# A change to a kernel

A Trainium2 kernel in raw Bass. Each change is traced through the code before it is run; then its result is given, and at the end why.

## The inputs

From the reference program:

~~~python
kernel_name = 'mk_conv_preact_d2_conv_nchw256_r4_b4fd0d'
~~~

The reference program's inputs, by name, type and shape:

~~~text
x: float32 [8, 64, 24, 24]
L0_conv_w_off: float32 [128, 64, 3, 3]
L0_conv_gamma: float32 [64]
L0_conv_beta: float32 [64]
L0_conv_w_pw: float32 [64, 64]
L1_conv_w1: float32 [8, 64]
L1_conv_b1: float32 [8]
L1_conv_w2: float32 [64, 8]
L1_conv_b2: float32 [64]
~~~

## The kernel

This version passes the check below. Parts that the changes do not touch are left out, as marked.

~~~python
import concourse.bass as bass
from concourse import mybir
from contextlib import ExitStack
def deform_conv_then_covariance_attention(nc, x, w_off, gamma, beta, w_pw, w1, b1, w2, b2, out):
    f32 = mybir.dt.float32
    i32 = mybir.dt.int32
    u32 = mybir.dt.uint32
    ALU = mybir.AluOpType
    ACT = mybir.ActivationFunctionType
    AXX = mybir.AxisListType.X
    MAX = bass.bass_isa.ReduceOp.max
    P = 128
    B, C, H, W = x.shape
    HID = w1.shape[0]
    T = B // 2
    PIX = H * W
    HH = H // 2
    Q = HH * W
    GR = W + 4
    GN = GR * GR
    GW = GR * (GR + 1)
    MR, MC = HH + 2, W + 2
    NP = HH // 2
    BANK = 512
    TP = Q // 3
    UNITS = 3 * T
    MAGIC = 1.5 * 2.0 ** 23
    ITERS = 5
    EPS = 1e-5
    HALF_BITS = 0x3F000000
    STATS = 6
    EARLY = range(1, 3)
# ... lines 33 to 36 left out
    with ctx:
        def sb(name, shape, dt=f32):
            return ctx.enter_context(nc.sbuf_tensor(name, shape, dt))
        def sem(name):
            return ctx.enter_context(nc.semaphore(name))
# ... lines 42 to 60 left out
        blockones = sb("ones_per_image", [P, P])
        wst = sb("w_pw_stacked", [P, C])
        ones = sb("ones", [P, P])
        id64 = sb("ident_per_image", [P, C])
# ... lines 65 to 116 left out
        sums = sb("bn_sums", [P, 2, 2])
        mom = sb("bn_moments", [P, 2])
# ... lines 119 to 124 left out
        rsum = sb("relu_sums", [P, B])
        srn = sb("sum_rows", [B, C])
        sapart = sb("sum_rows_apart", [B, B, C])
        mc = sb("x1_mean", [P, T])
        dev2 = sb("mean_deviation_squared", [P, T])
        dprod = sb("diagonal_products", [P, T, C])
        dsum = sb("second_moments", [P, T])
        q3 = sb("gn2_moment", [P, T])
        v3 = sb("gn2_var", [P, T])
        sd3 = sb("gn2_std", [P, T])
        rhs3 = sb("rstd_diagonals_and_shares", [P, T * C + T])
        vals = sb("rstd_and_mean_offset", [P, 2, T])
        tr = sb("trace", [P, T])
        rtr = sb("one_over_trace", [P, T])
        snorm = sb("sqrt_norm", [P, T])
        S = sb("ns_s", [P, T, C])
        X = sb("ns_u_and_factor", [P, T, 1 + C])
        vv = sb("pooled", [P, 2, T])
        hd = sb("hidden", [HID, 2, T])
        att = sb("attention", [P, T])
        ar = sb("attention_rstd", [P, T])
        s1 = sb("out_scale", [P, T])
        c1 = sb("out_shift", [P, T])
        yo = sb("result", [P, B, Q])
        gmap_d = nc.dram_tensor("gmap_scratch", [B * C, GN], f32).ap()
        off_d = nc.dram_tensor("offset_scratch", [P * B * Q, 2], f32).ap()
        off_dv = off_d.rearrange("(p b q) k -> p b (q k)", p=P, b=B)
        ps = ctx.enter_context(nc.psum_tensor("ps", [P, 8, BANK], f32))
        pstat = ps[:, 4, :]
        NS_BANK = (2, 6, 7, 3)
        Q_DVE, Q_ACT = (0, 2), (1, 3)
        XT_BANK = (0, 1, 2, 3, 5, 6)
        XT_ACT = (1, 3, 5)
        NAT_BANK = (5, 0, 1)
        pcov = ps[:, 7, 0:T * C].rearrange("p (t c) -> p t c", c=C)
        prow = ps[:, 3, 0:T * C].rearrange("p (t c) -> p t c", c=C)
        ptrace = ps[:, 3, T * C:T * C + T]
        places = pstat[:, 224:224 + Q]
        x_in = [sem(f"x_tile_in_{t}") for t in range(T)]
        w_in = sem("w_off_in")
        small_in = sem("small_inputs_in")
        wpn_zero = sem("w_pw_zeroed")
        pool_steps = sem("pool_steps")
        dve_steps = sem("dve_steps")
        act_steps = sem("act_steps")
        consts = sem("constants_ready")
# ... lines 171 to 203 left out
        late_steps = sem("dve_late_steps")
# ... lines 205 to 213 left out
        sums_ok = sem("bn_sums_ready")
# ... lines 215 to 217 left out
        rows_ok = sem("gather_rows_ready")
        slot_map_in = sem("slot_map_in")
        slot_off_in = sem("slot_offset_in")
        place_const_ok = sem("first_slot_place_constants_ready")
        place_steps = sem("first_slot_place_steps")
        place_ok = sem("first_slot_place_ready")
        slot_rc_ok = sem("first_slot_row_col_ready")
        tents_ok = sem("first_slot_tents_ready")
        weights_ok = sem("first_slot_weights_ready")
        bn_mv = sem("bn_moments_ready")
        bn_ps = sem("bn_channel_in_psum")
        bn_v = sem("bn_var_ready")
        bn_sd = sem("bn_std_ready")
        bn_ok = sem("bn_scale_ready")
        halfs_ok = sem("sum_of_halves_ready")
        xc_ok = sem("x_centered")
        xr_ok = sem("relu_out_ready")
        wst_ok = sem("w_pw_stacked_ready")
        pw_ok = sem("x1_t_in_psum")
        xt_act = sem("x1_t_copied_by_act")
        xt_dve = sem("x1_t_copied_by_dve")
        rs_ok = sem("relu_sums_ready")
        sums_ps = sem("x1_sums_in_psum")
        apart_ok = sem("sum_rows_apart_ready")
        mc_ok = sem("x1_mean_ready")
        gm_ps = sem("group_mean_in_psum")
        dev_ok = sem("mean_deviation_ready")
        cov_ps = sem("cov_in_psum")
        gn2_q = sem("gn2_moment_ready")
        gn2_vps = sem("gn2_var_in_psum")
        gn2_sd = sem("gn2_std_ready")
        rhs3_ok = sem("rstd_diagonals_ready")
        row_ps = sem("rstd_rows_in_psum")
        rtr_ok = sem("traces_ready")
        nat_ps = sem("x1_in_psum")
        nat_ok = sem("x1_ready")
        sn_ok = sem("sqrt_norm_ready")
        first_s_ok = sem("ns_first_s_ready")
        t_ok = sem("ns_factor_ready")
        q_ps = sem("ns_factor_squared_in_psum")
        q_ok = [sem(f"ns_factor_squared_ready_{k}") for k in range(2)]
        s_ps = sem("ns_next_s_in_psum")
        s_ok = sem("ns_next_s_ready")
# ... lines 261 to 271 left out
        class Steps:
            def __init__(self, eng, s, base=0, carrier=None):
                self.eng, self.s, self.base, self.n, self.carrier = eng, s, base, 0, carrier
            def then(self, ins):
                self.n = self.n + 1
                ins.then_inc(self.s, 1)
            def wait(self):
                self.eng.wait_ge(self.s, self.base + self.n)
                if self.carrier is not None:
                    self.eng.sem_inc(self.carrier, 1)
            def link(self, ins):
                self.then(ins)
                self.wait()
        def interior(b, p0, r0, c0):
            return gmap[p0:p0 + C, b, 0:GN].rearrange("p (r k) -> p r k", k=GR)[:, r0:r0 + H, c0:c0 + W]
        def conv_window(image_map, first, pairs):
            win = image_map[:, first:first + 2 * GR * pairs].rearrange("p (m k) -> p m k", k=2 * GR)
            return win[:, :, 0:2 * (GR - 2)].rearrange("p m (a k) -> p m a k", a=2)[:, :, :, 0:W]
        def windows(ap, n, step):
            return bass.AP(ap.tensor, ap.offset, [list(ap.ap[0]), [step, n]] + [list(d) for d in ap.ap[1:]])
        def level(t):
            return ps[:, NS_BANK[t], 0:1 + C]
        def rows(ap):
            return ap.rearrange("p (r k) -> p r k", k=W)
        def rows3(ap):
            return ap.rearrange("p d (r k) -> p d r k", k=W)
        chans, place, in_seven, image_row, offset_row, code = (found[:, j:j + 1] for j in range(6))
        in_half, first_row, at_W, row_bias, column_bias = (slp[:, 0:1], slp[:, 1:2], slp[:, 2:3], place_const[:, 0:1],
                                                           place_const[:, 1:2])
        magic, minus_magic, minus_two = (place_const[:, j:j + 1] for j in range(2, 5))
        def x_unit(u, first, cols):
            at = 2 * P * (u % 2) + first
            return ps[0:TP, XT_BANK[u // 2], at:at + cols]
        def xt_group(g):
            return xt[:, 2 * g:2 * g + 2].rearrange("p u h c -> p (u h c)"), ps[0:TP, XT_BANK[g], 0:4 * P]
# ... lines 307 to 309 left out
        def _(sp):
# ... lines 311 to 314 left out
            def copy_half_map(b):
                for hh in range(2):
                    first = GR * (1 + HH * hh) + 1
                    sp.dma_start(hmap[C * hh:C * hh + C, b].rearrange("p r k -> p (r k)"),
                                 gmap[0:C, b, first:first + MR * GR]).then_inc(half_map_in[b], 16)
            def save_map(b):
                sp.dma_start(gmap_d[bass.ds(b * C, C), :], gmap[0:C, b, 0:GN]).then_inc(gmap_saved, 16)
            def save_offsets(b):
                sp.wait_ge(off_ok, b + 1)
                sp.dma_start(off_dv[:, b, :], off[:, b].rearrange("p q k -> p (q k)")).then_inc(off_saved, 16)
# ... lines 325 to 345 left out
        def _(pool):
            steps = Steps(pool, pool_steps)
            nc.gpsimd.memset(gmap[:, :, 0:2 * GR + 2], 0.0).then_inc(maps_zero, 1)
            nc.gpsimd.memset(gmap[:, :, (H + 1) * GR + 2:GW], 0.0).then_inc(maps_zero, 1)
            nc.gpsimd.memset(windows(gmap[:, :, 3 * GR - 2:3 * GR + 2], H - 1, GR), 0.0).then_inc(maps_zero, 1)
            whole = dict(allow_small_or_imprecise_dtypes=True)
            steps.link(nc.gpsimd.iota(iotaq[:], [[1, B * Q]], base=0, channel_multiplier=0, **whole))
# ... lines 353 to 366 left out
            for hh in range(2):
                half = slice(C * hh, C * hh + C)
                pool.dma_start(wpn[half, half], w_pw).then_inc(small_in, 16)
                pool.dma_start(w1n[:, hh, :], w1).then_inc(small_in, 16)
                pool.dma_start(w2n[half, :], w2).then_inc(small_in, 16)
                pool.dma_start(gb[half, 0:1], gamma.rearrange("(c k) -> c k", k=1)).then_inc(small_in, 16)
# ... lines 373 to 381 left out
            def gather_map():
                nc.gpsimd.indirect_dma_start(slm[:].rearrange("p r k -> p (r k)"), None, gmap_d,
                                             bass.IndirectOffsetOnAxis(gidx[:, 1:2], 0)).then_inc(slot_map_in, 16)
            def gather_offset():
                nc.gpsimd.indirect_dma_start(slo[:], None, off_d, bass.IndirectOffsetOnAxis(gidx[:, 0:1], 0)
                                             ).then_inc(slot_off_in, 16)
# ... lines 388 to 411 left out
        def _(act):
            for par in range(2):
                act.dma_start(wn[C * par:C * par + C, :], w_off_rows[par]).then_inc(w_in, 16)
            def gn1_std(g, t0, t1):
                act.wait_ge(gn1_v, g)
                nc.scalar.activation(v1[:, t0:t1], v1[:, t0:t1], ACT.Sqrt, bias=eps[:]).then_inc(gn1_sd, 1)
            def normalised(b):
                t, src = b // 2, slice(C * (b % 2), C * (b % 2) + C)
                full = xp_[src, t, :].rearrange("p (r k) -> p r k", k=W)
                return full, dict(func=ACT.Identity, bias=nb1[src, t:t + 1], scale=r1[src, t:t + 1])
            def fill_gmap(b):
                if b == 0:
                    act.wait_ge(maps_zero, 3)
                full, gn = normalised(b)
                nc.scalar.activation(interior(b, 0, 2, 2), full, **gn).then_inc(gm_ok, 1)
            def left_differences(b, par):
                act.wait_ge(dx_ok, b + 1)
                if b >= 2:
                    act.wait_ge(image_done, b)
                nc.scalar.copy(rows3(hrow[:, par]), windows(dx[:, par, 0:HH, 0:W], 3, MC - 1)).then_inc(left_ok, 1)
                if b >= 2:
                    act.wait_ge(along, 4 * (b - 2) + 4)
                nc.scalar.copy(rows(mrow[:, par]), hmap[:, b, 0:HH, 1:1 + W]).then_inc(above_ok, 1)
            def positive_parts(b, par):
                act.wait_ge(conv_ok, b + 1)
                if b >= 2:
                    act.wait_ge(chosen, 2 * (b - 2) + 2)
                kq = ps[:, 2 * par:2 * par + 2, 0:Q].rearrange("p a (m k) -> p k a m", k=2)
                nc.scalar.activation(pos[:, par].rearrange("p k (a m) -> p k a m", a=2), kq,
                                     ACT.Relu).then_inc(pos_ok, 1)
            def save_offsets(b, par):
                flat = off[:, b].rearrange("p q k -> p (q k)")
                nc.scalar.copy(flat.rearrange("p (k n) -> p k n", k=2),
                               ps[:, 2 * par:2 * par + 2, 0:Q]).then_inc(off_ok, 1)
            def abs_parts(b, par):
                act.wait_ge(off_ok, b + 1)
                if b >= 2:
                    act.wait_ge(across, 2 * (b - 2) + 2)
                nc.scalar.activation(ab[:, par], off[:, b].rearrange("p q k -> p k q"), ACT.Abs).then_inc(abs_ok, 1)
            def far_mask(b):
                act.wait_ge(far_ok, b + 1)
                nc.scalar.activation(mask[:, b], far[:, b], ACT.Relu, bias=neg1[:],
                                     accum_out=excess[:, b:b + 1]).then_inc(mask_ok, 1)
            gn1_std(1, 0, 1)
            act.wait_ge(wtrans, 1)
            nc.scalar.copy(wt[:, 0:2, :].rearrange("p a n -> p (a n)"), ps[:, 5, 0:2 * P]).then_inc(pairs_ok, 1)
            act.wait_ge(gn1_ok, 1)
            fill_gmap(0)
            fill_gmap(1)
            act.wait_ge(wtrans, 2)
            nc.scalar.copy(wt[:, 3:6, :].rearrange("p a n -> p (a n)"), ps[:, 6, 0:3 * P]).then_inc(singles_ok, 1)
            for b in range(B):
                if b == 0:
# ... lines 465 to 488 left out
            nc.scalar.copy(w1t[:], ps[:, 7, P:P + HID])
            nc.scalar.copy(w2t[:], ps[0:HID, 7, 2 * P:3 * P]).then_inc(wready, 1)
            nc.scalar.activation(xmean[:], mv1[:, :, 0], ACT.Identity, scale=-1.0).then_inc(act_steps, 1)
            act.wait_ge(act_steps, 1)
            def center_x(t):
                nc.scalar.activation(xp_[:, t], xp_[:, t], ACT.Identity, bias=xmean[:, t:t + 1]).then_inc(xc_ok, 1)
            for t in range(2):
                center_x(t)
            act.wait_ge(places_ps, 1)
            act.wait_ge(rows_ok, 1)
            nc.scalar.activation(xr[:, 0], places, ACT.Sign, accum_out=counts[:, 1:2])
            nc.scalar.activation(xr[:, 1], mask[:, B - 1], ACT.Sign, accum_out=counts[:, 2:3]).then_inc(counts_ok, 1)
            act.wait_ge(place_const_ok, 5)
            slot_steps = Steps(act, place_steps)
# ... lines 503 to 506 left out
            nc.scalar.activation(slrc[:, 1:2], slrc[:, 0:1], ACT.Identity, bias=at_W,
                                 scale=-float(W)).then_inc(place_ok, 1)
            act.wait_ge(counts_ps, 1)
            nc.scalar.activation(mostrow[:], ps[0:1, 7, 0:P], ACT.Relu, bias=minus_two[0:1],
                                 accum_out=most[:]).then_inc(most_ok, 1)
            def sum_of_squares(g, b0, b1):
                act.wait_ge(zeroed, g + 1)
                nc.scalar.activation(x1[:, b0:b1], xd[:, b0:b1], ACT.Square,
                                     accum_out=sums[:, g, 1:2]).then_inc(sums_ok, 1)
            sum_of_squares(0, 0, STATS)
            center_x(2)
            act.wait_ge(positions_ok, 1)
            act.wait_ge(slot_rc_ok, 1)
            for k in range(2):
                last = nc.scalar.activation(stent[:, k], iotag[:], ACT.Abs, bias=slrc[:, k:k + 1], scale=-1.0)
            last.then_inc(act_steps, 1)
            act.wait_ge(act_steps, 2)
            nc.scalar.activation(stent[:], stent[:], ACT.Relu, bias=1.0, scale=-1.0).then_inc(tents_ok, 1)
            center_x(3)
            sum_of_squares(1, STATS, B)
            act.wait_ge(bn_v, 1)
            nc.scalar.activation(bnv[:, 0:1], bnv[:, 0:1], ACT.Sqrt, bias=eps[:], scale=-1.0).then_inc(bn_sd, 1)
            act.wait_ge(bn_ok, 1)
            for n, (b0, b1) in enumerate(((0, 1), (1, 2), (2, 4), (4, 6), (6, 8))):
                act.wait_ge(slot_put, n + 1)
                nc.scalar.activation(xr[:, b0:b1, :], xd[:, b0:b1, :], ACT.Relu, bias=bnv[:, 3:4],
                                     scale=bnv[:, 1:2]).then_inc(xr_ok, 1)
            for g in XT_ACT:
                act.wait_ge(pw_ok, g + 1)
                nc.scalar.copy(*xt_group(g)).then_inc(xt_act, 1)
            def copy_natural(j):
                act.wait_ge(nat_ps, j + 1)
                nc.scalar.activation(x1[:, j], ps[:, NAT_BANK[j % 3], 0:Q], ACT.Identity,
                                     bias=mv1[:, j // 2, 0:1]).then_inc(nat_ok, 1)
            for j in range(2):
                copy_natural(j)
            act.wait_ge(gn2_vps, 1)
            nc.scalar.activation(sd3[:], pstat[:, 48:48 + T], ACT.Sqrt, bias=eps[:], scale=0.5).then_inc(gn2_sd, 1)
            for j in range(2, 4):
                copy_natural(j)
            act.wait_ge(rtr_ok, 1)
            nc.scalar.activation(snorm[:], tr[:], ACT.Sqrt, scale=1.0 / PIX).then_inc(sn_ok, 1)
            nc.scalar.preload_act_table(ACT.Sigmoid)
            for k in range(ITERS - 1):
                for n, t in enumerate(Q_ACT):
                    act.wait_ge(q_ps, T * k + t + 1)
                    nc.scalar.copy(X[:, t], level(t)).then_inc(q_ok[1], 1)
                if k < ITERS - 2:
                    for t in range(T):
                        act.wait_ge(t_ok, T * (k + 1) + t + 1)
                        if k == 0:
                            act.wait_ge(u_ok, t + 1)
                        nc.scalar.copy(S[:, t], level(t)[:, 1:1 + C]).then_inc(s_ok, 1)
                if k in (1, 2):
                    copy_natural(3 + k)
            copy_natural(6)
            act.wait_ge(hid_ps, 1)
            nc.scalar.activation(hd[:], pstat[0:HID, 256:256 + B].rearrange("p (a n) -> p a n", a=2), ACT.Relu,
                                 bias=b1s[:]).then_inc(hid_ok, 1)
            copy_natural(7)
            act.wait_ge(att_ps, 1)
            nc.scalar.activation(att[:], pstat[:, 320:320 + T], ACT.Sigmoid, bias=b2s[:]).then_inc(att_ok, 1)
            act.wait_ge(out_scale_ok, 1)
            act.wait_ge(nat_ok, B)
            for y, x_now, t in ((yot[:, 1], x1t[:, 1], 1), (yo[:, B - 1], x1[:, B - 1], T - 1)):
                nc.scalar.activation(y, x_now, ACT.Identity, bias=c1[:, t:t + 1],
                                     scale=s1[:, t:t + 1]).then_inc(yo_ok[1], 1)
        @block.tensor
        def _(pe):
            mm = nc.tensor.matmul
            def stay_busy(n, bank):
                for _ in range(n):
                    mm(ps[:, bank, 0:P], ident[:], ident[:], start=True, stop=True)
            def gn1_group(g, t0, t1):
                pe.wait_ge(gn1_mv, g)
                n = 2 * (t1 - t0)
                rhs = mv1[:, t0:t1, :].rearrange("p t k -> p (t k)")
                mm(pstat[:, 2 * t0:2 * t0 + n], pairm[:], rhs, start=True, stop=True).then_inc(gn1_ps, 1)
            pe.wait_ge(ones_ok, 1)
            for n in (2, 2, 2, 2, 1):
# ... lines 587 to 592 left out
            def tap_to(rows, bank, at, k):
                return mm(ps[rows, bank, P * at:P * at + P], taps[:, k, :], ident[:], start=True, stop=True)
# ... lines 595 to 600 left out
            def conv(b, par, between=None):
# ... lines 602 to 604 left out
                else:
                    pe.wait_ge(first_shift_ok, 1)
                    pe.wait_ge(pairs_ok, 2)
                def tile(par_out, chunk, rows, slot, first, start, stop):
                    out = slice(C * par_out, C * par_out + C)
                    at = first + 2 * GR * (NP * chunk + 1 - par_out)
                    return mm(ps[out, 2 * par + chunk, 0:Q], wt[rows, slot, out], conv_window(gmap[rows, b], at, NP),
                              start=start, stop=stop)
# ... lines 613 to 632 left out
            nc.tensor.transpose(ps[:, 7, P:P + HID], w1n[:].rearrange("p a n -> p (a n)"), ident[0:HID, 0:HID])
            nc.tensor.transpose(ps[0:HID, 7, 2 * P:3 * P], w2n[:], ident[:]).then_inc(wtrans, 1)
            def start_unit(u):
                t, k = divmod(u, 3)
                pe.wait_ge(xc_ok, t + 1)
                for hh in range(2):
                    at = Q * hh + TP * k
                    mm(x_unit(u, P * hh, P), xp_[:, t, at:at + TP], ident[:], start=(u % 2 == 0 and hh == 0), stop=False)
            def finish_group(g):
                units = range(2 * g, 2 * g + 2)
                for u, par in [(u, par) for par in range(2) for u in units] if g == 0 else [
                        (u, par) for u in units for par in range(2)]:
                    t, k = divmod(u, 3)
                    pe.wait_ge(xr_ok, t + 2 if t else par + 1)
                    out = x_unit(u, 0, 2 * P).rearrange("p (h a c) -> p a h c", h=2, a=2)[:, par]
                    last = mm(out, xr[:, 2 * t + par, TP * k:TP * k + TP], wpt[:], start=False,
                              stop=(u % 2 == 1 and par == 1))
                last.then_inc(pw_ok, 1)
# ... lines 651 to 667 left out
            pe.wait_ge(bn_mv, 1)
            mm(pstat[:, 32:34], halfs[:], mom[:], start=True, stop=True).then_inc(bn_ps, 1)
            stay_busy(9, 7)
            def covariance(t):
                group = (3 * t + 2) // 2
                pe.wait_ge(xt_act, sum(g <= group for g in XT_ACT))
                pe.wait_ge(xt_dve, sum(g <= group for g in range(len(XT_BANK)) if g not in XT_ACT))
                for k in range(3):
                    for hh in range(2):
                        for par in range(2):
                            m = xt[:, 3 * t + k, hh, C * par:C * par + C]
                            last = mm(pcov[C * par:C * par + C, t], m, m, start=(t == 0 and k == 0 and hh == 0),
                                      stop=(t == T - 1 and k == 2 and hh == 1))
                return last
            def remove_means(t):
                pe.wait_ge(apart_ok, 1)
                for par in range(2):
                    mm(pcov[C * par:C * par + C, t], sapart[:, 2 * t + par], srn[:], start=False, stop=False)
            def natural(j, pieces=range(3)):
                if j >= 3:
                    pe.wait_ge(nat_ok, j - 2)
                t, hh = divmod(j, 2)
                for k in pieces:
                    last = nc.tensor.transpose(ps[:, NAT_BANK[j % 3], TP * k:TP * k + TP], xt[:, 3 * t + k, hh],
                                               ident[0:TP, 0:TP])
                if k == 2:
                    last.then_inc(nat_ps, 1)
# ... lines 695 to 701 left out
            pe.wait_ge(rs_ok, T)
            mm(pstat[0:B, 64:64 + C], rsum[:], wst[:], start=True, stop=True)
            for par in range(2):
                last = mm(pstat[C * par:C * par + C, 52:52 + T], wst[:], rsum[:, par:B:2], start=True, stop=True)
            last.then_inc(sums_ps, 1)
            finish_group(5)
            covariance(2)
            pe.wait_ge(mc_ok, 1)
            mm(pstat[:, 56:56 + T], pairm[:], mc[:], start=True, stop=True).then_inc(gm_ps, 1)
            for t in range(T):
                remove_means(t)
            covariance(3).then_inc(cov_ps, 1)
            natural(0)
            natural(1)
            stay_busy(2, 2)
            pe.wait_ge(gn2_q, 1)
            mm(pstat[:, 48:48 + T], pairm[:], q3[:], start=True, stop=True).then_inc(gn2_vps, 1)
            natural(2)
            natural(3)
            stay_busy(3, 2)
            pe.wait_ge(rhs3_ok, 1)
            mm(ps[:, 3, 0:T * C + T], blockones[:], rhs3[:], start=True, stop=True).then_inc(row_ps, 1)
            natural(4)
            natural(5)
            stay_busy(3, 2)
            factor, square, with_u = X[:, :, 1:1 + C], X[:, :, 1:1 + C], X[:]
            def products(t, out, left, right):
                for par in range(2):
                    h = slice(C * par, C * par + C)
                    last = mm(out[h], left[h, t], right[h, t], start=True, stop=True)
                return last
            for k in range(ITERS - 1):
                for t in range(T):
                    pe.wait_ge(t_ok, T * k + t + 1)
                    if k == 1:
                        pe.wait_ge(u_ok, t + 1)
                    if k:
                        pe.wait_ge(s_ok, T * (k - 1) + t + 1)
                    products(t, level(t), factor, with_u).then_inc(q_ps, 1)
                for t in range(T):
                    pe.wait_ge(q_ok[t % 2], 2 * k + t // 2 + 1)
                    if k:
                        products(t, level(t)[:, 1:1 + C], S, square).then_inc(s_ps, 1)
                    else:
# ... lines 746 to 756 left out
            mm(pstat[0:HID, 256:256 + B], w1t[:], vv[:].rearrange("p a n -> p (a n)"), start=True,
               stop=True).then_inc(hid_ps, 1)
            natural(7, range(2, 3))
            pe.wait_ge(hid_ok, 1)
# ... lines 761 to 765 left out
        def _(dve):
            v = nc.vector
            steps = Steps(dve, dve_steps)
            link, then, wait = steps.link, steps.then, steps.wait
            v.memset(ones[:], 1.0).then_inc(ones_ok, 1)
            for j in range(32):
# ... lines 772 to 774 left out
            then(v.memset(ident[:], 0.0))
            wait()
            link(v.transpose(lanet[:], lane[:]))
            for q in range(0, P, 32):
# ... lines 779 to 781 left out
            def later_constants():
                v.memset(wpn[:], 0.0).then_inc(wpn_zero, 1)
                v.memset(vv[:], 0.0)
                v.memset(X[:, :, 0:1], 1.0)
                v.memset(zero[:], 0.0)
                v.memset(neg1[:], -1.0).then_inc(image_done, 1)
            def over(m, k):
                g = m[:].rearrange("p (g k) -> p g k", k=k)
                return [g[:, :, j:j + 1].broadcast_to([P, P // k, k]) for j in range(k)]
            dve.wait_ge(consts, 1)
            v.tensor_tensor(pairm[:].rearrange("p (g k) -> p g k", k=2), *over(ident, 2), ALU.add).then_inc(mats, 1)
            def sum_of_halves():
                idh = ident[:].rearrange("p (h c) -> p h c", h=2)
                h0, h1 = (idh[:, j:j + 1, :].broadcast_to([P, 2, C]) for j in range(2))
                v.tensor_tensor(halfs[:].rearrange("p (h c) -> p h c", h=2), h0, h1, ALU.add).then_inc(halfs_ok, 1)
            def late_constants():
                link(v.tensor_tensor(id64[:], ident[:, 0:C], ident[:, C:P], ALU.add))
                then(v.tensor_scalar(id15[:], id64[:], 1.5, None, ALU.mult))
                dve.wait_ge(wready, 1)
                v.tensor_tensor(wst[:], wpt[:, 0:C], wpt[:, C:P], ALU.add).then_inc(wst_ok, 1)
            def gn1_mean_var(t0, t1):
                for t in range(t0, t1):
                    dve.wait_ge(x_in[t], 16)
                    for k in range(2):
                        then(v.bn_stats(st1[:, t, k, :], xp_[:, t, Q * k:Q * k + Q]))
                wait()
                for t in range(t0, t1):
                    last = v.bn_aggr(mv1[:, t, :], st1[:, t].rearrange("p a n -> p (a n)"))
                last.then_inc(gn1_mv, 1)
            def gn1_scale(g, t0, t1):
                dve.wait_ge(gn1_ps, g)
                view = pstat[:, 0:2 * T].rearrange("p (t k) -> p t k", t=T)[:, t0:t1, :]
                dev = dev1[:, t0:t1]
                link(v.scalar_tensor_tensor(dev, view[:, :, 0], -0.5, mv1[:, t0:t1, 0], ALU.mult, ALU.add))
                link(v.tensor_tensor(dev, dev, dev, ALU.mult))
                v.scalar_tensor_tensor(v1[:, t0:t1], view[:, :, 1], 0.5, dev, ALU.mult, ALU.add).then_inc(gn1_v, 1)
                dve.wait_ge(gn1_sd, g)
                link(v.reciprocal(r1[:, t0:t1], v1[:, t0:t1]))
                v.scalar_tensor_tensor(nb1[:, t0:t1], view[:, :, 0], -0.5, r1[:, t0:t1], ALU.mult,
                                       ALU.mult).then_inc(gn1_ok, 1)
# ... lines 822 to 832 left out
            def differences(b, par):
                dve.wait_ge(half_map_in[b], 32)
                v.tensor_tensor(dx[:, par], hmap[:, b, :, 1:MC], hmap[:, b, :, 0:MC - 1],
                                ALU.subtract).then_inc(dx_ok, 1)
# ... lines 837 to 842 left out
                def largest_offset():
                    dve.wait_ge(abs_ok, b + 1)
                    v.tensor_tensor(far[:, b], ab[:, par, 0], ab[:, par, 1], ALU.max).then_inc(far_ok, 1)
# ... lines 846 to 881 left out
            def early_image(b, par):
# ... lines 883 to 900 left out
                dve.wait_ge(off_ok, b + 1)
                v.tensor_tensor(h[:, 0:2], h[:, 0:2], windows(off[:, b, :, 1], 2, 0), ALU.mult).then_inc(along, 1)
                dve.wait_ge(abs_ok, b + 1)
                v.tensor_tensor(far[:, b], ab[:, par, 0], ab[:, par, 1], ALU.max).then_inc(far_ok, 1)
# ... lines 905 to 909 left out
            def zero_far(g, b0, b1):
                v.scalar_tensor_tensor(xd[:, b0:b1], mask[:, b0:b1], 0.0, xd[:, b0:b1], ALU.is_equal, ALU.mult,
                                       accum_out=sums[:, g, 0:1]).then_inc(zeroed, 1)
            def locate_slot():
                dve.wait_ge(positions_ok, 1)
# ... lines 915 to 947 left out
            v.tensor_tensor(sw[:], stent[:, 0, :].unsqueeze(2).broadcast_to([P, H, W]),
                            stent[:, 1:2, :].broadcast_to([P, H, W]), ALU.mult).then_inc(weights_ok, 1)
            dve.wait_ge(most_ok, 1)
            more = v.value_load(most[0:1, :].bitcast(i32))
# ... lines 952 to 956 left out
            def find_slot(steps):
                link, then = steps.link, steps.then
                for dst, by, mark in ((row, W, then), (img, Q, link)):
                    mark(v.tensor_scalar(dst, at, 1.0 / by, 0.5 / by - 0.5, ALU.mult, ALU.add))
                for dst, mark in ((row, then), (img, link)):
                    mark(v.tensor_scalar(dst, dst, MAGIC, MAGIC, ALU.add, ALU.subtract))
                v.scalar_tensor_tensor(gidx[:, 0:1], at, 1.0, f_row0[:], ALU.add, ALU.add)
                v.scalar_tensor_tensor(gidx[:, 1:2], img, float(C), chan[:], ALU.mult, ALU.add).then_inc(rows_ok, 1)
                then(v.tensor_scalar(maskf, iotaf, at, None, ALU.is_equal))
                then(v.scalar_tensor_tensor(slr[:, 0:1], img, -float(HH), row, ALU.mult, ALU.add))
                link(v.scalar_tensor_tensor(slr[:, 1:2], row, -float(W), at, ALU.mult, ALU.add))
                link(v.tensor_tensor(slr[:], slr[:], rowcol0[:], ALU.add))
# ... lines 969 to 981 left out
                link(v.tensor_tensor(inner, inner, tent[:, 1:2, :].broadcast_to([P, H, W]), ALU.mult))
                link(v.reduce_sum(slrow[:], inner, AXX))
                link(v.scalar_tensor_tensor(spare[:, 0:W], slrow[:], 1.0, tent[:, 0, :], ALU.mult, ALU.mult,
                                            accum_out=slval[:]))
            with v.If(more > HALF_BITS):
                first = Steps(dve, after_steps)
                dve.wait_ge(slot_map_in, 16)
                dve.wait_ge(slot_rc_ok, 1)
                dve.wait_ge(sums_ok, 2)
                yof = yo[:].rearrange("p b q -> p (b q)")
                first.link(v.tensor_scalar(yof, farf, 1.0, None, ALU.is_gt))
                v.reduce_sum(count[:], yof, AXX).then_inc(count_ok, 1)
                dve.wait_ge(rounds_max_ok, 1)
                v.tensor_copy(mosti[:], rounds_max[:]).then_inc(rounds_ok, 1)
                dve.wait_ge(rounds_ok, 1)
                rounds = v.value_load(mosti[0:1, :])
                with v.Fori(0, rounds) as n:
                    PER = 21
                    again = Steps(dve, loop_steps, n * PER, carrier=dve_held)
# ... lines 1001 to 1004 left out
                    again.then(v.copy_predicated(farf, maskf.bitcast(i32), neg1[:].broadcast_to([P, B * Q])))
                    sample_slot(n + 2, again)
                    again.link(v.copy_predicated(xdf, maskf.bitcast(i32), slval[:].broadcast_to([P, B * Q])))
                    assert again.n == PER, again.n
                first.then(v.memset(maskf, 0.0))
                first.then(v.memset(counts[:, 0:1], 0.0))
                first.then(v.memset(sums[:, 1], 0.0))
                first.then(v.reduce_sum(sums[:, 0, 0:1], xdf, AXX))
                first.link(v.scalar_tensor_tensor(yof, xdf, 1.0, xdf, ALU.mult, ALU.mult, accum_out=sums[:, 0, 1:2]))
            late = Steps(dve, late_steps)
            link, then, wait = late.link, late.then, late.wait
            dve.wait_ge(sums_ok, 2)
            then(v.tensor_tensor(mom[:], sums[:, 0], sums[:, 1], ALU.add))
            dve.wait_ge(slot_map_in, 16)
            dve.wait_ge(counts_ok, 1)
            dve.wait_ge(weights_ok, 1)
            link(v.scalar_tensor_tensor(rows(yo[:, 0:2].rearrange("p b q -> p (b q)")), slm[:, 2:2 + H, 2:2 + W],
                                        counts[:, 0:1], sw[:], ALU.mult, ALU.mult, accum_out=slval[:]))
            v.tensor_tensor(mom[:, 0:1], mom[:, 0:1], slval[:], ALU.add)
            v.scalar_tensor_tensor(mom[:, 1:2], slval[:], slval[:], mom[:, 1:2], ALU.mult, ALU.add).then_inc(bn_mv, 1)
            def put_slot(b0, b1):
                v.copy_predicated(xd[:, b0:b1].rearrange("p b q -> p (b q)"),
                                  mask[:, b0:b1].rearrange("p b q -> p (b q)").bitcast(i32),
                                  slval[:].broadcast_to([P, (b1 - b0) * Q])).then_inc(slot_put, 1)
            put_slot(0, 1)
            dve.wait_ge(bn_ps, 1)
            link(v.tensor_scalar(g2[:], pstat[:, 32:34], -0.5 / (B * Q), None, ALU.mult))
            v.scalar_tensor_tensor(bnv[:, 0:1], g2[:, 0:1], g2[:, 0:1], g2[:, 1:2], ALU.mult,
# ... lines 1033 to 1038 left out
            for b in range(2, B, 2):
                put_slot(b, b + 2)
            def copy_group(g):
                dve.wait_ge(pw_ok, g + 1)
                v.tensor_copy(*xt_group(g)).then_inc(xt_dve, 1)
            def relu_sums(j):
                dve.wait_ge(xr_ok, j + 2)
                v.reduce_sum(rsum[:, 2 * j:2 * j + 2], xr[:, 2 * j:2 * j + 2], AXX).then_inc(rs_ok, 1)
            copy_group(0)
            relu_sums(0)
            relu_sums(1)
            copy_group(2)
            relu_sums(2)
            late_constants()
            relu_sums(3)
            copy_group(4)
            dve.wait_ge(sums_ps, 1)
            srow = pstat[0:B, 64:64 + C]
            v.tensor_scalar(srn[:], srow, -1.0 / PIX, None, ALU.mult)
            v.tensor_tensor(sapart[:], windows(srow, B, 0), ident[0:B, 0:B].unsqueeze(2).broadcast_to([B, B, C]),
                            ALU.mult).then_inc(apart_ok, 1)
            link(v.scalar_tensor_tensor(mc[:], pstat[:, 52:52 + T], 1.0 / PIX, mv1[:, :, 0], ALU.mult, ALU.add))
            dve.sem_inc(mc_ok, 1)
            dve.wait_ge(gm_ps, 1)
            gm2 = pstat[:, 56:56 + T]
            then(v.scalar_tensor_tensor(vals[:, 1], gm2, -0.5, mv1[:, :, 0], ALU.mult, ALU.add))
            link(v.scalar_tensor_tensor(mc[:], gm2, -0.5, mc[:], ALU.mult, ALU.add))
            then(v.tensor_tensor(dev2[:], mc[:], mc[:], ALU.mult))
            dve.wait_ge(cov_ps, 1)
            link(v.tensor_tensor(dprod[:], pcov, windows(id64[:], T, 0), ALU.mult))
            link(v.reduce_sum(dsum[:], dprod[:], AXX))
            v.scalar_tensor_tensor(q3[:], dsum[:], 1.0 / PIX, dev2[:], ALU.mult, ALU.add).then_inc(gn2_q, 1)
            dve.wait_ge(gn2_vps, 1)
            dve.wait_ge(gn2_sd, 1)
            link(v.reciprocal(vals[:, 0], sd3[:]))
            then(v.tensor_tensor(rhs3[:, 0:T * C].rearrange("p (t c) -> p t c", c=C), windows(id64[:], T, 0),
                                 vals[:, 0].unsqueeze(2).broadcast_to([P, T, C]), ALU.mult))
            link(v.tensor_tensor(v3[:], vals[:, 0], vals[:, 0], ALU.mult))
            v.tensor_tensor(rhs3[:, T * C:T * C + T], dsum[:], v3[:], ALU.mult).then_inc(rhs3_ok, 1)
            then(v.tensor_tensor(dprod[:], pcov, vals[:, 0].unsqueeze(2).broadcast_to([P, T, C]), ALU.mult))
            dve.wait_ge(row_ps, 1)
            then(v.reciprocal(rtr[:], ptrace))
            v.tensor_copy(tr[:], ptrace).then_inc(rtr_ok, 1)
            wait()
            def first_s(t):
                v.scalar_tensor_tensor(S[:, t], dprod[:, t], rtr[:, t:t + 1], prow[:, t], ALU.mult,
                                       ALU.mult).then_inc(first_s_ok, 1)
            def first_factor(t):
                dve.wait_ge(first_s_ok, t + 1)
                v.scalar_tensor_tensor(X[:, t, 1:1 + C], S[:, t], -0.5, id15[:], ALU.mult, ALU.add).then_inc(t_ok, 1)
            first_s(0)
            for t in range(1, T):
                first_s(t)
                first_factor(t - 1)
            first_factor(T - 1)
            for k in range(ITERS - 1):
# ... lines 1095 to 1097 left out
                for t in range(T):
# ... lines 1099 to 1101 left out
                    if k == 0:
                        v.tensor_copy(X[:, t, 0:1], level(t)[:, 0:1]).then_inc(u_ok, 1)
            v.tensor_tensor(rstd_offset[:], vals[:, 1], mv1[:, :, 0], ALU.subtract).then_inc(rstd_offset_ok, 1)
            dve.wait_ge(rstd_offset_ok, 1)
            v.tensor_tensor(rstd_offset[:], rstd_offset[:], vals[:, 0], ALU.mult).then_inc(rstd_offset_ok, 1)
            dve.wait_ge(vec_ps, 1)
            dve.wait_ge(sn_ok, 1)
            for par in range(2):
                h = slice(C * par, C * par + C)
# ... lines 1111 to 1117 left out
            then(v.tensor_tensor(c1[:], att[:], rstd_offset[:], ALU.mult))
            wait()
            v.tensor_scalar(s1[:], ar[:], 1.0, None, ALU.add).then_inc(out_scale_ok, 1)
            dve.wait_ge(out_scale_ok, 1)
            for y, x_now, t in ((yot[:, 0], x1t[:, 0], 0), (yot[:, 2], x1t[:, 2], 2), (yo[:, B - 2], x1[:, B - 2], 3)):
                v.tensor_scalar(y, x_now, s1[:, t:t + 1], c1[:, t:t + 1], ALU.mult, ALU.add).then_inc(yo_ok[0], 1)
_INS = ['x', 'L0_conv_w_off', 'L0_conv_gamma', 'L0_conv_beta', 'L0_conv_w_pw',
        'L1_conv_w1', 'L1_conv_b1', 'L1_conv_w2', 'L1_conv_b2']
_OUTS = [((8, 64, 24, 24), 'float32')]
def kernel(**inputs):
# ... lines 1128 to 1133 left out
    for name in _INS:
        a = _np.ascontiguousarray(inputs[name])
        arrays[f"in_{name}_dram"] = a
        args.append(nc.dram_tensor(f"in_{name}_dram", a.shape, _mybir.dt.from_np(a.dtype), kind="ExternalInput").ap())
    for i, (shape, dtype) in enumerate(_OUTS):
        dt = _mybir.dt.from_np(_np.dtype(dtype))
        args.append(nc.dram_tensor(f"out_{i}_dram", shape, dt, kind="ExternalOutput").ap())
# ... lines 1141 to 1144 left out
~~~

## The check

Each version is built for the chip and then run in the instruction-level simulator with its race detector on. The run must end, and the outputs must be finite and agree with the reference within bounds. A version can fail by a data race, a semaphore race, a deadlock, NaN or inf, wrong values, a read of memory that it has not written, or a refusal by the build. The simulator fills memory that was never written with NaN and refuses most reads of bytes that still belong to an earlier tile.

## Change 1, to the kernel above

~~~diff
--- before.py
+++ after.py
@@ -132,9 +132,11 @@
         q3 = sb("gn2_moment", [P, T])
         v3 = sb("gn2_var", [P, T])
         sd3 = sb("gn2_std", [P, T])
-        rhs3 = sb("rstd_diagonals_and_shares", [P, T * C + T])
+        rhs3 = sb("rstd_diagonals", [P, T, C])
+        share = sb("trace_shares", [P, T])
+        srt = sb("rstd_over_trace", [P, T])
+        covs = sb("cov", [P, T, C])
         vals = sb("rstd_and_mean_offset", [P, 2, T])
-        tr = sb("trace", [P, T])
         rtr = sb("one_over_trace", [P, T])
         snorm = sb("sqrt_norm", [P, T])
         S = sb("ns_s", [P, T, C])
@@ -151,14 +153,14 @@
         off_dv = off_d.rearrange("(p b q) k -> p b (q k)", p=P, b=B)
         ps = ctx.enter_context(nc.psum_tensor("ps", [P, 8, BANK], f32))
         pstat = ps[:, 4, :]
-        NS_BANK = (2, 6, 7, 3)
+        NS_BANK = (2, 7, 6, 3)
         Q_DVE, Q_ACT = (0, 2), (1, 3)
         XT_BANK = (0, 1, 2, 3, 5, 6)
-        XT_ACT = (1, 3, 5)
+        XT_ACT = (2, 4, 5)
         NAT_BANK = (5, 0, 1)
         pcov = ps[:, 7, 0:T * C].rearrange("p (t c) -> p t c", c=C)
-        prow = ps[:, 3, 0:T * C].rearrange("p (t c) -> p t c", c=C)
-        ptrace = ps[:, 3, T * C:T * C + T]
+        ptrace = pstat[:, 60:60 + T]
+        ROW_BANK = (2, 3)
         places = pstat[:, 224:224 + Q]
         x_in = [sem(f"x_tile_in_{t}") for t in range(T)]
         w_in = sem("w_off_in")
@@ -224,6 +226,7 @@
         slot_rc_ok = sem("first_slot_row_col_ready")
         tents_ok = sem("first_slot_tents_ready")
         weights_ok = sem("first_slot_weights_ready")
+        mom_ok = sem("bn_moments_without_slot_ready")
         bn_mv = sem("bn_moments_ready")
         bn_ps = sem("bn_channel_in_psum")
         bn_v = sem("bn_var_ready")
@@ -242,13 +245,17 @@
         mc_ok = sem("x1_mean_ready")
         gm_ps = sem("group_mean_in_psum")
         dev_ok = sem("mean_deviation_ready")
+        first_cov_ps = sem("cov_of_three_pairs_in_psum")
         cov_ps = sem("cov_in_psum")
+        products_ok = sem("diagonal_products_ready")
+        cov_ok = sem("cov_in_sbuf")
+        share_ok = sem("trace_shares_ready")
+        trace_ps = sem("traces_in_psum")
         gn2_q = sem("gn2_moment_ready")
         gn2_vps = sem("gn2_var_in_psum")
         gn2_sd = sem("gn2_std_ready")
         rhs3_ok = sem("rstd_diagonals_ready")
         row_ps = sem("rstd_rows_in_psum")
-        rtr_ok = sem("traces_ready")
         nat_ps = sem("x1_in_psum")
         nat_ok = sem("x1_ready")
         sn_ok = sem("sqrt_norm_ready")
@@ -291,6 +298,12 @@
             return bass.AP(ap.tensor, ap.offset, [list(ap.ap[0]), [step, n]] + [list(d) for d in ap.ap[1:]])
         def level(t):
             return ps[:, NS_BANK[t], 0:1 + C]
+        def cov_of(t):
+            return pcov[:, t] if t < T - 1 else ps[:, 6, 0:C]
+        def row_pair(k):
+            return ps[:, ROW_BANK[k], 0:2 * C]
+        def row_of(t):
+            return row_pair(t // 2)[:, C * (t % 2):C * (t % 2) + C]
         def rows(ap):
             return ap.rearrange("p (r k) -> p r k", k=W)
         def rows3(ap):
@@ -524,6 +537,10 @@
             nc.scalar.activation(stent[:], stent[:], ACT.Relu, bias=1.0, scale=-1.0).then_inc(tents_ok, 1)
             center_x(3)
             sum_of_squares(1, STATS, B)
+            act.wait_ge(sums_ok, 2)
+            for k in range(2):
+                nc.scalar.activation(mom[:, k:k + 1], sums[:, 1, k:k + 1], ACT.Identity,
+                                     bias=sums[:, 0, k:k + 1]).then_inc(mom_ok, 1)
             act.wait_ge(bn_v, 1)
             nc.scalar.activation(bnv[:, 0:1], bnv[:, 0:1], ACT.Sqrt, bias=eps[:], scale=-1.0).then_inc(bn_sd, 1)
             act.wait_ge(bn_ok, 1)
@@ -538,14 +555,17 @@
                 act.wait_ge(nat_ps, j + 1)
                 nc.scalar.activation(x1[:, j], ps[:, NAT_BANK[j % 3], 0:Q], ACT.Identity,
                                      bias=mv1[:, j // 2, 0:1]).then_inc(nat_ok, 1)
-            for j in range(2):
-                copy_natural(j)
+            act.wait_ge(products_ok, 1)
+            nc.scalar.copy(covs[:, 0:T - 1], pcov[:, 0:T - 1]).then_inc(cov_ok, 1)
+            act.wait_ge(products_ok, 2)
+            nc.scalar.copy(covs[:, T - 1], cov_of(T - 1)).then_inc(cov_ok, 1)
+            copy_natural(0)
             act.wait_ge(gn2_vps, 1)
             nc.scalar.activation(sd3[:], pstat[:, 48:48 + T], ACT.Sqrt, bias=eps[:], scale=0.5).then_inc(gn2_sd, 1)
-            for j in range(2, 4):
+            for j in range(1, 4):
                 copy_natural(j)
-            act.wait_ge(rtr_ok, 1)
-            nc.scalar.activation(snorm[:], tr[:], ACT.Sqrt, scale=1.0 / PIX).then_inc(sn_ok, 1)
+            act.wait_ge(trace_ps, 1)
+            nc.scalar.activation(snorm[:], ptrace, ACT.Sqrt, scale=1.0 / PIX).then_inc(sn_ok, 1)
             nc.scalar.preload_act_table(ACT.Sigmoid)
             for k in range(ITERS - 1):
                 for n, t in enumerate(Q_ACT):
@@ -676,13 +696,17 @@
                     for hh in range(2):
                         for par in range(2):
                             m = xt[:, 3 * t + k, hh, C * par:C * par + C]
-                            last = mm(pcov[C * par:C * par + C, t], m, m, start=(t == 0 and k == 0 and hh == 0),
+                            last = mm(cov_of(t)[C * par:C * par + C], m, m, start=(t == 0 and k == 0 and hh == 0),
                                       stop=(t == T - 1 and k == 2 and hh == 1))
                 return last
             def remove_means(t):
                 pe.wait_ge(apart_ok, 1)
+                if t == T - 1:
+                    pe.wait_ge(xt_act, len(XT_ACT))
                 for par in range(2):
-                    mm(pcov[C * par:C * par + C, t], sapart[:, 2 * t + par], srn[:], start=False, stop=False)
+                    last = mm(cov_of(t)[C * par:C * par + C], sapart[:, 2 * t + par], srn[:], start=(t == T - 1),
+                              stop=(t == T - 2))
+                return last
             def natural(j, pieces=range(3)):
                 if j >= 3:
                     pe.wait_ge(nat_ok, j - 2)
@@ -708,22 +732,25 @@
             covariance(2)
             pe.wait_ge(mc_ok, 1)
             mm(pstat[:, 56:56 + T], pairm[:], mc[:], start=True, stop=True).then_inc(gm_ps, 1)
-            for t in range(T):
-                remove_means(t)
+            for t in range(T - 1):
+                last = remove_means(t)
+            last.then_inc(first_cov_ps, 1)
+            remove_means(T - 1)
             covariance(3).then_inc(cov_ps, 1)
             natural(0)
             natural(1)
-            stay_busy(2, 2)
             pe.wait_ge(gn2_q, 1)
             mm(pstat[:, 48:48 + T], pairm[:], q3[:], start=True, stop=True).then_inc(gn2_vps, 1)
             natural(2)
             natural(3)
-            stay_busy(3, 2)
-            pe.wait_ge(rhs3_ok, 1)
-            mm(ps[:, 3, 0:T * C + T], blockones[:], rhs3[:], start=True, stop=True).then_inc(row_ps, 1)
+            pe.wait_ge(share_ok, 1)
+            mm(ptrace, blockones[:], share[:], start=True, stop=True).then_inc(trace_ps, 1)
+            for k in range(2):
+                pe.wait_ge(rhs3_ok, k + 1)
+                mm(row_pair(k), blockones[:], rhs3[:, 2 * k:2 * k + 2].rearrange("p t c -> p (t c)"), start=True,
+                   stop=True).then_inc(row_ps, 1)
             natural(4)
             natural(5)
-            stay_busy(3, 2)
             factor, square, with_u = X[:, :, 1:1 + C], X[:, :, 1:1 + C], X[:]
             def products(t, out, left, right):
                 for par in range(2):
@@ -733,6 +760,8 @@
             for k in range(ITERS - 1):
                 for t in range(T):
                     pe.wait_ge(t_ok, T * k + t + 1)
+                    if k == 0:
+                        pe.wait_ge(first_s_ok, min(t + 2, T))
                     if k == 1:
                         pe.wait_ge(u_ok, t + 1)
                     if k:
@@ -988,6 +1017,7 @@
                 dve.wait_ge(slot_map_in, 16)
                 dve.wait_ge(slot_rc_ok, 1)
                 dve.wait_ge(sums_ok, 2)
+                dve.wait_ge(mom_ok, 2)
                 yof = yo[:].rearrange("p b q -> p (b q)")
                 first.link(v.tensor_scalar(yof, farf, 1.0, None, ALU.is_gt))
                 v.reduce_sum(count[:], yof, AXX).then_inc(count_ok, 1)
@@ -1011,15 +1041,15 @@
                 first.then(v.memset(sums[:, 1], 0.0))
                 first.then(v.reduce_sum(sums[:, 0, 0:1], xdf, AXX))
                 first.link(v.scalar_tensor_tensor(yof, xdf, 1.0, xdf, ALU.mult, ALU.mult, accum_out=sums[:, 0, 1:2]))
+                first.link(v.tensor_tensor(mom[:], sums[:, 0], sums[:, 1], ALU.add))
             late = Steps(dve, late_steps)
             link, then, wait = late.link, late.then, late.wait
-            dve.wait_ge(sums_ok, 2)
-            then(v.tensor_tensor(mom[:], sums[:, 0], sums[:, 1], ALU.add))
             dve.wait_ge(slot_map_in, 16)
             dve.wait_ge(counts_ok, 1)
             dve.wait_ge(weights_ok, 1)
             link(v.scalar_tensor_tensor(rows(yo[:, 0:2].rearrange("p b q -> p (b q)")), slm[:, 2:2 + H, 2:2 + W],
                                         counts[:, 0:1], sw[:], ALU.mult, ALU.mult, accum_out=slval[:]))
+            dve.wait_ge(mom_ok, 2)
             v.tensor_tensor(mom[:, 0:1], mom[:, 0:1], slval[:], ALU.add)
             v.scalar_tensor_tensor(mom[:, 1:2], slval[:], slval[:], mom[:, 1:2], ALU.mult, ALU.add).then_inc(bn_mv, 1)
             def put_slot(b0, b1):
@@ -1045,13 +1075,12 @@
                 dve.wait_ge(xr_ok, j + 2)
                 v.reduce_sum(rsum[:, 2 * j:2 * j + 2], xr[:, 2 * j:2 * j + 2], AXX).then_inc(rs_ok, 1)
             copy_group(0)
-            relu_sums(0)
-            relu_sums(1)
-            copy_group(2)
-            relu_sums(2)
+            copy_group(1)
+            for j in range(3):
+                relu_sums(j)
             late_constants()
             relu_sums(3)
-            copy_group(4)
+            copy_group(3)
             dve.wait_ge(sums_ps, 1)
             srow = pstat[0:B, 64:64 + C]
             v.tensor_scalar(srn[:], srow, -1.0 / PIX, None, ALU.mult)
@@ -1064,24 +1093,33 @@
             then(v.scalar_tensor_tensor(vals[:, 1], gm2, -0.5, mv1[:, :, 0], ALU.mult, ALU.add))
             link(v.scalar_tensor_tensor(mc[:], gm2, -0.5, mc[:], ALU.mult, ALU.add))
             then(v.tensor_tensor(dev2[:], mc[:], mc[:], ALU.mult))
+            dve.wait_ge(first_cov_ps, 1)
+            v.tensor_tensor(dprod[:, 0:T - 1], pcov[:, 0:T - 1], windows(id64[:], T - 1, 0),
+                            ALU.mult).then_inc(products_ok, 1)
+            dve.wait_ge(products_ok, 1)
+            v.reduce_sum(dsum[:, 0:T - 1], dprod[:, 0:T - 1], AXX)
             dve.wait_ge(cov_ps, 1)
-            link(v.tensor_tensor(dprod[:], pcov, windows(id64[:], T, 0), ALU.mult))
-            link(v.reduce_sum(dsum[:], dprod[:], AXX))
+            v.scalar_tensor_tensor(dprod[:, T - 1], cov_of(T - 1), 1.0, id64[:], ALU.mult, ALU.mult,
+                                   accum_out=dsum[:, T - 1:T]).then_inc(products_ok, 1)
+            dve.wait_ge(products_ok, 2)
             v.scalar_tensor_tensor(q3[:], dsum[:], 1.0 / PIX, dev2[:], ALU.mult, ALU.add).then_inc(gn2_q, 1)
             dve.wait_ge(gn2_vps, 1)
+            link(v.tensor_scalar(v3[:], pstat[:, 48:48 + T], 0.5, EPS, ALU.mult, ALU.add))
+            then(v.reciprocal(v3[:], v3[:]))
             dve.wait_ge(gn2_sd, 1)
             link(v.reciprocal(vals[:, 0], sd3[:]))
-            then(v.tensor_tensor(rhs3[:, 0:T * C].rearrange("p (t c) -> p t c", c=C), windows(id64[:], T, 0),
-                                 vals[:, 0].unsqueeze(2).broadcast_to([P, T, C]), ALU.mult))
-            link(v.tensor_tensor(v3[:], vals[:, 0], vals[:, 0], ALU.mult))
-            v.tensor_tensor(rhs3[:, T * C:T * C + T], dsum[:], v3[:], ALU.mult).then_inc(rhs3_ok, 1)
-            then(v.tensor_tensor(dprod[:], pcov, vals[:, 0].unsqueeze(2).broadcast_to([P, T, C]), ALU.mult))
-            dve.wait_ge(row_ps, 1)
-            then(v.reciprocal(rtr[:], ptrace))
-            v.tensor_copy(tr[:], ptrace).then_inc(rtr_ok, 1)
-            wait()
+            v.tensor_tensor(share[:], dsum[:], v3[:], ALU.mult).then_inc(share_ok, 1)
+            for k in range(2):
+                pair = slice(2 * k, 2 * k + 2)
+                v.tensor_tensor(rhs3[:, pair], windows(id64[:], 2, 0),
+                                vals[:, 0, pair].unsqueeze(2).broadcast_to([P, 2, C]), ALU.mult).then_inc(rhs3_ok, 1)
+            dve.wait_ge(trace_ps, 1)
+            link(v.reciprocal(rtr[:], ptrace))
+            link(v.tensor_tensor(srt[:], rtr[:], vals[:, 0], ALU.mult))
             def first_s(t):
-                v.scalar_tensor_tensor(S[:, t], dprod[:, t], rtr[:, t:t + 1], prow[:, t], ALU.mult,
+                dve.wait_ge(cov_ok, 1 + t // (T - 1))
+                dve.wait_ge(row_ps, t // 2 + 1)
+                v.scalar_tensor_tensor(S[:, t], covs[:, t], srt[:, t:t + 1], row_of(t), ALU.mult,
                                        ALU.mult).then_inc(first_s_ok, 1)
             def first_factor(t):
                 dve.wait_ge(first_s_ok, t + 1)
~~~

### Trace

1. Hunks in order.
 - SBUF: `rhs3` becomes [P,T,C]; `share`, `srt`, `covs` are new; `tr` goes.
 - PSUM: `NS_BANK` (2,7,6,3); `XT_ACT` (2,4,5); `prow` goes; `ptrace` moves from bank 3 to bank 4 columns 60:64; `ROW_BANK` (2,3).
 - Semaphores: `mom_ok`, `first_cov_ps`, `products_ok`, `cov_ok`, `share_ok`, `trace_ps` added; `rtr_ok` removed.
 - Helpers `cov_of` (t=3 in bank 6), `row_pair`, `row_of`.
 - ACT: `mom` sums; `covs` copies; natural copies reordered; `snorm` reads `ptrace`.
 - PE: covariance split over banks 7 and 6; `stay_busy` calls removed; trace and row matmuls split; a `first_s_ok` wait.
 - DVE: wait in the If, `mom` moved, copy groups 0, 1, 3, new diagonal/trace chain.

2. `mom`. ACT executes `act.wait_ge(sums_ok, 2)`, so its own two `sums[:, g, 1]` writes are complete. `sums[:, g, 0]` came from DVE under `zeroed`, which ACT waited for at 1 and 2. Two Identity activations with [P,1] bias give sums1 + sums0; `mom_ok` ends at 2. In the If, DVE waits `mom_ok` 2 before `memset(sums[:, 1])`, then recomputes `mom` with `first.link`. On the other path, `dve.wait_ge(mom_ok, 2)` precedes both `mom` updates and `put_slot(0, 1)`, so the lost `sums_ok` wait on that path is covered, the overwrite of `xd` included.

3. Copy groups. ACT now does 2, 4, 5 in that order, DVE 0, 1, 3. `covariance(0)`: group 1, xt_act ≥ 0, xt_dve ≥ 2. `covariance(1)`: group 2, 1 and 2. `covariance(2)`: group 4, 2 and 3. `covariance(3)`: group 5, 3 and 3. Each count covers the needed groups. A wait for 0 is met at once.

4. Could this deadlock? PE waits `rs_ok` 4 before `finish_group(5)`. DVE reaches `relu_sums(3)` after groups 0 and 1 only; `copy_group(3)` needs pw_ok 4. The PE order in 695-701 is left out, so only printed dependencies are closed; no printed wait points backwards.

5. Bank 6. Group 5 occupied it; `remove_means(3)` waits `xt_act` 3 before writing `cov_of(3)`. Its start=True goes to partitions 0-63 and 64-127, separate quadrants, so neither clears the other. `covariance(3)` then adds with start=False. Bank 7 starts at t=0, and t=1,2 find clear bits in other columns. Accumulation is right.

6. Does `first_cov_ps` cover all three pairs? It sits on the last matmul of `remove_means(2)`, and the Trainium skill's TensorE page says matmuls complete in program order. DVE reads bank 7, PE goes on in bank 6. ACT reads bank 7 only after `products_ok` 1, bank 6 only after 2: the two readers are separated.

7. `dsum`. `reduce_sum` writes columns 0:3 without an increment; the following `scalar_tensor_tensor` writes column 3 and raises `products_ok` to 2. VectorE is strict FIFO, and the wait at 2 precedes `q3`. `dev2`, written earlier, is covered too. `id64` was linked in `late_constants`.

8. Algebra. v3 = 1/(0.5·var+EPS) replaces rstd², and `share` = dsum·v3. `srt` = rstd/trace; S = cov·srt·row, as before. `srt`, `rtr` and `vals` are linked before use. `rhs3` halves are [P,2,C], flattened to 128 columns for `row_pair`. Each stt has one PSUM input.

9. Reuse by the iteration. t=0 writes bank 2, where rows 0 and 1 lie: `first_s_ok` 2. t=1 writes bank 7: 3, whose `first_s` already required `cov_ok` 1. t=2 writes bank 6: 4, and `first_s(3)` required `cov_ok` 2. t=3 writes bank 3: 4. All closed. Bank 2 and 3 row writes follow the copies of groups 2 and 3, established by the covariance waits.

10. Naturals. `natural(3)` needs nat_ok 1, given by `copy_natural(0)` before ACT's `gn2_vps` wait. `natural(4)` and `natural(5)` need 2 and 3, given after `sd3`. ACT's `trace_ps` wait follows copies 1 to 3, whose transposes PE issued earlier. No cycle.

11. Bank 4, `pstat`. `ptrace` columns 60:64 lie between 56:60 and 64:128: free among printed uses. PE writes them after `share_ok`; DVE's read of 48:52 is linked and ACT's is awaited through `gn2_sd`, so PE against readers is ordered.

12. What of reader against reader in bank 4? After `gn2_vps` reaches 1, ACT runs `activation(sd3[:], pstat[:, 48:48 + T]` and DVE runs `v.tensor_scalar(v3[:], pstat[:, 48:48 + T]`. DVE's `gn2_sd` wait comes after its read; ACT has no wait on DVE. Formerly DVE did no PSUM read there.

13. The same with the trace: after `trace_ps` 1, ACT reads `ptrace` for `snorm` and DVE reads it for `reciprocal(rtr`. The removed code had DVE copy `ptrace` to `tr` and release ACT by `rtr_ok`, so only DVE touched PSUM. Nothing now orders the pair.

14. Is that a conflict when both only read? The Trainium skill's PSUM page counts two engines on one bank and quadrant as a collision, reads against reads included, with wrong data for the readers. The code elsewhere treats it so: ACT waits `u_ok` before reading `level(t)` columns that DVE's copy of column 0 does not overlap, and step 6 separates the covariance readers. Actual overlap in time depends on ACT's natural copies finishing late, and whether the detector judges by order or by overlap is not settled by the code.

15. Space grows by roughly 1 KiB for `covs`; small.

16. Accumulation, slots, algebra and waits close. What remains is two unordered ACT/DVE read pairs in bank 4; the `sd3`/`v3` pair is met first, then `ptrace`. The forecast is a PSUM bank conflict, held with moderate confidence because both parties are reads.

Verdict before the run: it fails with a data race (chance of passing: 45 in 100).

### Result

The version failed with a data race.

~~~text
PsumBankConflict: PSUM bank conflict (core 0): Activation READ(ps) and the earlier DVE READ(ps) both use PSUM bank 4, partitions 0-31, and nothing orders them: the earlier instruction is DVE instruction #206 and engine Activation is only synchronized with DVE instructions through #205.
Prior Instruction I-1597 : DVE TensorScalarPtr wait:S[gn2_var_in_psum]>=1 out=[dt.float32@gn2_var_set:[[4, 128], [1, 4]]] in=[dt.float32@ps_set+2096:[[4096, 128], [1, 4]], 0.5, 0.00001] op0=AluOpType.mult reverse0=False op1=AluOpType.add reverse1=False apply_transpose=False is_tensor_scalar_addr=False is_scalar_tensor_tensor=False is_tensor_tensor_scan=False negate_second_output=False  update:S[dve_late_steps]++1
Current Instruction I-409 : ACT Activation wait:S[gn2_var_in_psum]>=1 out=[dt.float32@gn2_std_set:[[4, 128], [1, 4]]] in=[dt.float32@ps_set+2096:[[4096, 128], [1, 4]], dt.float32@eps_set:[[1, 128], [1, 1]], 0.5, 0] func=ActivationFunctionType.Sqrt  update:S[gn2_std_ready]++1
~~~

## Trying a fix

Step 12 found this fault: DVE #206 is the `v3` read and Activation I-409 the `sd3` read, both of bank 4, ordered only after `gn2_vps`. Step 13's `ptrace` pair has the same slip. DVE should wait for `gn2_sd` first; ACT should read `ptrace` after `first_s_ok` 1.

~~~diff
--- before.py
+++ after.py
@@ -566,4 +566,5 @@
                 copy_natural(j)
             act.wait_ge(trace_ps, 1)
+            act.wait_ge(first_s_ok, 1)
             nc.scalar.activation(snorm[:], ptrace, ACT.Sqrt, scale=1.0 / PIX).then_inc(sn_ok, 1)
             nc.scalar.preload_act_table(ACT.Sigmoid)
@@ -1105,7 +1106,7 @@
             v.scalar_tensor_tensor(q3[:], dsum[:], 1.0 / PIX, dev2[:], ALU.mult, ALU.add).then_inc(gn2_q, 1)
             dve.wait_ge(gn2_vps, 1)
+            dve.wait_ge(gn2_sd, 1)
             link(v.tensor_scalar(v3[:], pstat[:, 48:48 + T], 0.5, EPS, ALU.mult, ALU.add))
             then(v.reciprocal(v3[:], v3[:]))
-            dve.wait_ge(gn2_sd, 1)
             link(v.reciprocal(vals[:, 0], sd3[:]))
             v.tensor_tensor(share[:], dsum[:], v3[:], ALU.mult).then_inc(share_ok, 1)
~~~

The `gn2_sd` wait puts the ACT read before the DVE read. `first_s(0)` follows the linked `reciprocal(rtr`, so its increment orders that read before `snorm`. It needs `cov_ok` 1, given earlier by ACT, and `row_ps` 1, which needs nothing from `snorm`, so no cycle arises. No semaphore or space is added. The remaining risk is a later conflict hidden by this stop, in the iteration or the left-out lines; it is judged small. Chance of passing: 85 in 100.

The patched version passed the check.

The run confirms that the two orders remove the reported conflict and that no deadlock or later fault appears; the patched version was not run on a chip. The patch cures the fault. It gives up the overlap of the `v3` chain with ACT's square root, and `first_s_ok` holds `snorm` past the `ptrace` read; an increment on `reciprocal(rtr[:], ptrace)` would hold it less. No run tested either hunk alone.

## Why change 1 failed

The rule comes from the Trainium skill's PSUM page and from the message: two engines on one bank and quadrant must be ordered, reads against reads included.

Before the change DVE made no PSUM read between its `gn2_vps` and `gn2_sd` waits, and `rtr_ok` with the copy `tr` kept ACT out of `ptrace`.

On a chip, overlapping reads raise `PSUM_COLLISION` and mostly return wrong data, by the same page. Whether these four-element reads would overlap in a given run was not tested.

The trace in hindsight. The forecast was right. Step 12 decided it: it names the `sd3`/`v3` pair that the message reports, and step 16 says that this pair is met first.

Step 13's `ptrace` pair was a second real lack of order in the failing version. The patched version orders it with `first_s_ok`; no run reported it by itself.

Step 14 is false in "depends on ACT's natural copies finishing late". Late copies part the two reads. Overlap needs ACT to have finished the copies in front of its read (`copy_natural(0)` for `sd3`, copies 1 to 3 for `snorm`) before DVE's read ends.

Its doubt whether the detector judges by order or overlap is settled by "nothing orders them", and step 16's doubt about two reads is settled too.

Step 4 rested on left-out lines, and step 11 on printed uses only.

To carry over. When a change gives a second engine a PSUM read of a bank and quadrant that another engine also reads, look for a wait that orders the two reads, even though neither writes. A semaphore that releases both of them does not order one against the other.
